# A change to a kernel

A Trainium2 kernel in raw Bass. Each change is traced through the code before it is run; then its result is given, and at the end why.

## The inputs

From the reference program:

~~~python
kernel_name = 'mk_gps_d1_gnn_r8_4f2f99'
~~~

The reference program's inputs, by name, type and shape:

~~~text
x: float32 [12500, 256]
src: int32 [200000]
dst: int32 [200000]
edge_weight: float32 [200000]
L0_gnn_W: float32 [256, 256]
L0_gnn_b: float32 [256]
L0_mix_Wq: float32 [256, 256]
L0_mix_Wkv: float32 [512, 256]
L0_mix_Wproj: float32 [256, 256]
L0_mix_bproj: float32 [256]
L0_ffn_Wg: float32 [256, 8]
L0_ffn_bg: float32 [8]
L0_ffn_bias: float32 [8]
L0_ffn_W1: float32 [8, 256, 512]
L0_ffn_b1: float32 [8, 512]
L0_ffn_W2: float32 [8, 512, 256]
L0_ffn_b2: float32 [8, 256]
~~~

## The kernel

This version passes the check below. Parts that the changes do not touch are left out, as marked.

~~~python
from contextlib import ExitStack
from concourse.bass import DynSlice
class Steps:
    def __init__(self, eng, sem):
        self.eng, self.sem, self.base, self.count = eng, sem, 0, 0
    def done(self, instruction):
        instruction.then_inc(self.sem, 1)
        self.count += 1
    def settle(self):
        self.eng.wait_ge(self.sem, self.base + self.count)
    def mark(self):
        return self.base + self.count
# ... lines 13 to 15 left out
        self.before, self.per_turn = self.count, per_turn
        self.base, self.count = turn * per_turn + self.before, 0
    def leave(self, turns):
        assert self.count == self.per_turn, (self.count, self.per_turn)
        self.base, self.count = 0, self.before + turns * self.per_turn
# ... lines 21 to 24 left out
def gps_layer(nc, x, src, dst, edge_weight, gnn_W, gnn_b, mix_Wq, mix_Wkv, mix_Wproj, mix_bproj,
# ... lines 26 to 28 left out
    F32, BF16, I32 = mybir.dt.float32, mybir.dt.bfloat16, mybir.dt.int32
    ALU, ACT, AX = mybir.AluOpType, mybir.ActivationFunctionType, mybir.AxisListType.X
    ds = bass.ds
    Offset = bass.IndirectOffsetOnAxis
    P = 128
    N, C = x.shape
    E = src.shape[0]
    KC = C // P
    NB = -(-N // P)
    LAST = N - (NB - 1) * P
    PAIRS = NB // 2
    HEADS, HD = 8, 32
    EXPERTS, _, HID = ffn_W1.shape
    KH = HID // P
    EPS = 1e-5
    NG = -(-E // P)
    GC = 21
    K = -(-NG // GC)
    NGP = K * GC
    SEG = -(-NG // P)
# ... lines 49 to 53 left out
    STEP = 3
    M = K // STEP
    GS = STEP * GC
    CG = GC * P
    R = 32
    G8 = 8
    PER = R // G8
    SLOTS = P * R
    PIECES = 4
    PAD = 1 << 14
    assert NB * 2 * (G8 - 1) + CG <= SLOTS and K % STEP == 0 and NCOL >= NGP and M % 5 == 0 and TAIL_REST
    SET, RING = 4, 4
# ... lines 66 to 72 stand in the diff
    TB = 2 * TURN
    TURNS = PAIRS // TURN
    TURNS_1 = TURNS * 3 // 7
    HALF_PAIRS = [TURNS_1 * TURN, (TURNS - TURNS_1) * TURN]
    HALF_BEGIN = [0, HALF_PAIRS[0]]
    NBX = 2 * max(HALF_PAIRS)
    TX = [-(-((4 * n * P + EXPERTS * (P - 1)) // P) // 4) * 4 for n in HALF_PAIRS]
    TXS = sum(TX)
    XPP = 2
    G1, GROUPS = TX[0] // 4, TXS // 4
    SPARE = 2
    BACK = HALF_PAIRS[0] - SPARE
    assert PAIRS % TURN == 0 and max(TX) <= P * XPP and G1 + 1 + BACK < GROUPS and SPARE == 2 and HALF_PAIRS[1] % 4 == 0
# ... lines 86 to 92 stand in the diff
    y_sorted = [nc.dram_tensor("y_sorted0", (TX[0] * P, C), F32, kind="Internal").ap()]
    NB2 = 2 * HALF_PAIRS[1]
    y_token = nc.dram_tensor("y_token", (2 * NB2 * P + 4 * P, C), F32, kind="Internal").ap()
    number_sorted = nc.dram_tensor("number_sorted", (P * TX[1], 1), I32, kind="Internal").ap()
    acc_dram = nc.dram_tensor("acc_dram", (P, 2 * SPARE * C), F32, kind="Internal").ap()
    with ExitStack() as whole:
        def sem(name):
            return whole.enter_context(nc.semaphore(name))
        def sb(name, shape, dtype, scope=whole):
            return scope.enter_context(nc.sbuf_tensor(name, shape, dtype))
        ident = sb("ident", [P, P], F32)
        tri = sb("tri", [P, P], BF16)
        ones_bf = sb("ones_bf", [P, P], BF16)
# ... lines 106 to 111 left out
        tiles_f = sb("tiles_f", [P, 4], F32)
        sorting = ExitStack()
        record_0 = sb("record_0", [P, NCOL, 2], I32, sorting)
        rank_g = sb("rank_g", [P, NCOL], BF16, sorting)
        block_g = sb("block_g", [P, NCOL, 2], BF16, sorting)
        counts = sb("counts", [P, K, GC, 2], F32, sorting)
        place_f = sb("place_f", [P, K, GC, 2], F32, sorting)
        place_i = sb("place_i", [P, K, GC, 2], I32, sorting)
# ... lines 120 to 128 stand in the diff
        slot_group = sb("slot_group", [P, STEP, PER], F32, sorting)
        placed = sb("placed", [P, 4, P], BF16, sorting)
        number_fill = sb("number_fill", [P, TX[1]], I32, sorting)
        zeros_list = sb("zeros_list", [P, 4 * C], F32, sorting)
        tri_f = sb("tri_f", [P, P], F32, sorting)
        diff_f = sb("diff_f", [P, P], F32, sorting)
        ident_s = sb("ident_s", [P, P], BF16, sorting)
        half_mask = sb("half_mask", [P, 2], BF16, sorting)
# ... lines 137 to 152 left out
        onehot = sb("onehot", [P, 2, GS, NB], BF16, counting)
        counting.close()
        rows = sb("rows", [P, STEP, CG], BF16, sorting)
        hot_t = sb("hot_t", [P, STEP, CG], BF16, sorting)
# ... lines 157 to 163 stand in the diff
        iota_n = sb("iota_n", [P, P], F32, early)
        ident_bf = sb("ident_bf", [P, P], BF16, early)
        records = sb("records", [P, TC, 3], I32, early)
        tile_row = sb("tile_row", [1, TC], I32, early)
        gather_stage = sb("gather_stage", [P, RING, SET, 3], I32, early)
# ... lines 169 to 173 left out
        ctx_t = sb("ctx_t", [P, KC, P], F32, early)
        ksum = sb("ksum", [P, C], F32, early)
        mix_w = sb("mix_w", [P, KC, C], F32, early)
# ... lines 177 to 186 stand in the diff
        bias_in = sb("bias_in", [P, 2, C], F32, inputs)
        inputs.close()
        attention = ExitStack()
# ... lines 190 to 241 left out
        bank = [whole.enter_context(nc.psum_tensor(f"bank{i}", [P, 512], F32)) for i in range(8)]
        s_const = sem("s_const")
# ... lines 244 to 250 left out
        s_zeroed = sem("s_zeroed")
        s_blank = sem("s_blank")
# ... lines 253 to 265 left out
        s_runs = sem("s_runs")
        s_left = sem("s_left")
        s_jump = sem("s_jump")
# ... lines 269 to 273 left out
        s_looked = sem("s_looked")
        s_found = sem("s_found")
        s_dest = sem("s_dest")
# ... lines 277 to 285 stand in the diff
        s_past = sem("s_past")
        s_tile_psum = sem("s_tile_psum")
        s_tile_row = sem("s_tile_row")
# ... lines 289 to 353 left out
        spare_back = w1[:, LAST_SLOTS:LAST_SLOTS + SPARE, :, :].rearrange("p s a n -> p s (a n)").rearrange(
            "p s (u k c) -> p s u k c", u=2, k=2)
# ... lines 356 to 367 stand in the diff
        def _(sp):
            sp.wait_ge(s_const, 1)
            for tile, arr in ((src_i, src), (dst_i, dst), (w_in, edge_weight.bitcast(I32))):
# ... lines 371 to 373 left out
                sp.dma_start(tile[0:TAIL_FULL, FULL_SEG, :],
                             arr[whole_rows:whole_rows + TAIL_FULL * P].rearrange("(p j) -> p j", j=P)).then_inc(s_edges, 16)
# ... lines 376 to 400 stand in the diff
                bring_rows(c)
# ... lines 402 to 417 stand in the diff
            sp.wait_ge(s_late, 1)
            sp.dma_start(acc[0:LAST, NB - 1, :], x[(NB - 1) * P:N, :]).then_inc(s_x, 16)
# ... lines 420 to 425 left out
            sp.wait_ge(s_records, len(PARTS))
# ... lines 427 to 448 left out
            def load_experts(half):
                sp.dma_start(xtile_row[:, :, half * TX[0]:half * TX[0] + TX[half]],
                             xtile_dram[half, :, 0:TX[half]].unsqueeze(0)).then_inc(s_xtile_row[half], 16)
# ... lines 452 to 474 left out
            sp.dma_start(numbers[:, :], number_sorted.rearrange("(p t) a -> p (t a)", p=P)).then_inc(s_numbers, 16)
# ... lines 476 to 483 left out
            for slot in range(2):
                sp.wait_ge(s_y_out[slot], TX[1] // 2 * 16)
# ... lines 486 to 496 left out
        def _(pool):
            steps = Steps(pool, s_pool)
            pool.memset(src_i[:, SEG - 1, :], NB * P)
            pool.memset(dst_i[:, SEG - 1, :], 0)
            pool.memset(w_in[:, SEG - 1, :], 0).then_inc(s_const, 1)
            pool.memset(zeros_list[:, :], 0.0).then_inc(s_const, 1)
            pool.iota(number_fill[:, :], [[0, TX[1] // 4], [P, 4]], base=2 * NB2 * P, channel_multiplier=1)
            pool.iota(iota_b[:, :], [[1, NB]], base=0, channel_multiplier=0, allow_small_or_imprecise_dtypes=True)
            pool.iota(iota_q[:, :], [[1, P]], base=0, channel_multiplier=0, allow_small_or_imprecise_dtypes=True)
            pool.iota(row_no[:, :], [[1, 1]], base=0, channel_multiplier=1, allow_small_or_imprecise_dtypes=True)
            pool.iota(slot_group[:, :, :], [[0, STEP], [1, PER]], base=0, channel_multiplier=PER,
                      allow_small_or_imprecise_dtypes=True)
            pool.memset(eps_col[:, :], EPS)
            pool.memset(counts[:, :, :, :], 0.0)
            steps.done(pool.memset(half_mask[:, :], 1.0))
            steps.done(pool.memset(ones_bf[:, :], 1.0))
            steps.done(pool.memset(ident[:, :], 0.0))
            steps.done(pool.memset(tri_f[:, :], 1.0))
            steps.settle()
            pool.affine_select(out=half_mask[:, 0:1], in_=half_mask[:, 0:1], pattern=[[0, 1]], compare_op=ALU.is_ge,
                               fill=0.0, base=P // 2 - 1, channel_multiplier=-1)
            pool.affine_select(out=tri[:, :], in_=ones_bf[:, :], pattern=[[1, P]], compare_op=ALU.is_gt,
                               fill=0.0, base=0, channel_multiplier=-1)
            pool.affine_select(out=tri_f[:, :], in_=tri_f[:, :], pattern=[[1, P]], compare_op=ALU.is_gt,
                               fill=0.0, base=0, channel_multiplier=-1)
            steps.done(pool.affine_select(out=ident[:, :], in_=ident[:, :], pattern=[[-1, P]], compare_op=ALU.not_equal,
                                          fill=1.0, base=0, channel_multiplier=1))
            steps.settle()
            pool.tensor_copy(ident_s[:, :], ident[:, :])
            pool.affine_select(out=diff_f[:, :], in_=ident[:, :], pattern=[[-1, P]], compare_op=ALU.not_equal,
# ... lines 527 to 545 stand in the diff
            steps.done(pool.tensor_copy(ident_bf[:, :], ident[:, :]))
            steps.settle()
            pool.engine_nop().then_inc(s_late, 1)
            pool.iota(iota_n[:, :], [[1, P]], base=0, channel_multiplier=0, allow_small_or_imprecise_dtypes=True)
# ... lines 550 to 552 left out
            pool.affine_select(out=row_ok[:, 1, :], in_=row_ok[:, 1, :], pattern=[[0, P]], compare_op=ALU.is_ge,
                               fill=0.0, base=LAST - 1, channel_multiplier=-1)
            heads = head_mask[:, :].rearrange("p (h d) -> p h d", d=HD)
            steps.done(pool.affine_select(out=heads, in_=heads, pattern=[[-HD, P // HD], [0, HD]],
                                          compare_op=ALU.is_ge, fill=0.0, base=0, channel_multiplier=1))
            steps.settle()
            steps.done(pool.affine_select(out=heads, in_=heads, pattern=[[HD, P // HD], [0, HD]],
                                          compare_op=ALU.is_ge, fill=0.0, base=HD - 1, channel_multiplier=-1))
# ... lines 561 to 565 left out
            def gather_set(slot):
                pass_gate()
                for j in range(SET):
                    pool.indirect_dma_start(
                        out=message[:, slot, j, :], out_offset=None, in_=h_table,
                        in_offset=Offset(ap=gather_stage[:, slot, j, 0:1], axis=0)).then_inc(s_message[slot], 16)
# ... lines 572 to 584 left out
            pool.iota(iota_x[:, :], [[1, XPP]], base=0, channel_multiplier=XPP,
                      allow_small_or_imprecise_dtypes=True).then_inc(s_const, 1)
# ... lines 587 to 589 left out
            def scatter_rows(half, slot):
                for u in range(2):
                    for k in range(2):
                        pool.indirect_dma_start(
                            out=x_sorted[half], out_offset=Offset(ap=pos_stage[:, slot, u, k:k + 1], axis=0),
                            in_=moving[half][:, slot, u, :], in_offset=None).then_inc(s_sent[half][slot], 16)
# ... lines 596 to 603 left out
            def send_2(i, turn, slot, first=False):
# ... lines 605 to 618 left out
                for u in range(2):
                    for k in range(2):
                        pool.indirect_dma_start(
                            out=number_sorted, out_offset=Offset(ap=number_pos[:, slot, 0, u, k:k + 1], axis=0),
                            in_=number_pos[:, slot, 1, u, k:k + 1], in_offset=None).then_inc(s_sent[1][slot], 16)
# ... lines 624 to 635 left out
            pool.wait_ge(s_blank, 48)
# ... lines 637 to 651 left out
            def scatter_y(group, j):
                pool.wait_ge(s_fy, group * 4 + (j + 1))
                pass_gate()
                pool.indirect_dma_start(
                    out=y_token, out_offset=Offset(ap=number_stage[:, j:j + 1], axis=0),
                    in_=fy[:, j % 2, :], in_offset=None).then_inc(s_y_out[j % 2], 16)
            def fetch_1(i):
# ... lines 659 to 661 left out
                for k in range(2):
                    for u in range(2):
                        pool.indirect_dma_start(
                            out=spare[:, k * 2 + u, :], out_offset=None, in_=y_sorted[0],
                            in_offset=Offset(ap=pos_stage[:, 0, u, k:k + 1], axis=0)).then_inc(s_back_1, 16)
            def store_1(i):
                at = pool.snap(i + SPARE)
# ... lines 669 to 672 left out
            for slot in range(2):
                pool.wait_ge(s_fy_out[slot], TX[0] // 2 * 16)
# ... lines 675 to 699 left out
            for slot in range(2):
                pool.wait_ge(s_y_out[slot], TX[1] // 2 * 16)
            for pair in range(SPARE):
                stage_pos(pair, pair)
                steps.settle()
                for u in range(2):
                    for k in range(2):
                        pool.indirect_dma_start(
                            out=spare_back[:, pair, u, k, :], out_offset=None, in_=y_sorted[0],
                            in_offset=Offset(ap=pos_stage[:, pair, u, k:k + 1], axis=0)).then_inc(s_spare_back, 16)
# ... lines 710 to 715 stand in the diff
                act.activation(block_g[:, 4 * P * r:4 * P * r + n, :],
                               bank[7 - r % 2][:, 0:n].unsqueeze(2).to_broadcast([P, n, 2]), ACT.Copy).then_inc(s_block_g, 1)
            act.wait_ge(s_const, 3)
            by_group = counts[:, :, :, :].rearrange("p k g h -> p (k g) h")
            for k in range(-(-M // BANK_BATCHES)):
                first, last = k * BANK_BATCHES, min((k + 1) * BANK_BATCHES, M)
                act.wait_ge(s_hots_read, last)
                act.activation(by_group[0:NB, first * GS:last * GS, :].rearrange("p g h -> p (g h)"),
                               bank[k][0:NB, 0:2 * GS * (last - first)], ACT.Copy).then_inc(s_counts, 1)
            words_bf = record_0[:, :, :].rearrange("p g w -> p (g w)").bitcast(BF16).rearrange("p (g c) -> p g c", c=PIECES)
            for i in range(TURNED):
                act.wait_ge(s_turned, i + 1)
                ps = bank[7 - 2 * (i % 2)]
                if i < SEG:
                    act.activation(words_bf[:, i * P:(i + 1) * P, :], ps[:, :].rearrange("p (c t) -> p t c", c=PIECES),
                                   ACT.Copy).then_inc(s_turned_out, 1)
                else:
                    a = (i - SEG) * 4 * P
                    n = min(4 * P, NCOL - a)
                    act.activation(rank_g[:, a:a + n], ps[:, 0:n], ACT.Copy, scale=0.5).then_inc(s_turned_out, 1)
# ... lines 736 to 745 stand in the diff
            for i in range(4):
                act.wait_ge(s_wt_psum, i + 1)
                ps = bank[2 + i][:, :].rearrange("p (k a n) -> p k a n", k=KC, a=2)
                into = [w_cat[:, :, 3 * C:4 * C], w_cat[:, :, C:2 * C], w_cat[:, :, 2 * C:3 * C], wp_t[:, :, :]][i]
                act.activation(into.rearrange("p k (a n) -> p k a n", a=2), ps, ACT.Copy).then_inc(s_wt, 1)
            act.wait_ge(s_var, TURNS)
            act.activation(rstd[:, :], row_mean[:, :, 1], ACT.Sqrt, bias=eps_col[:, :]).then_inc(s_std, 1)
            def project(g, slot, first=False):
                act.wait_ge(s_xt_psum, g + 1)
                act.activation(xn_t[:, slot, :, :].rearrange("p k n -> p (k n)"), bank[2][:, :], ACT.Copy).then_inc(s_xt, 1)
# ... lines 756 to 792 left out
            def copy_qt(g, slot, first=False):
# ... lines 794 to 796 left out
                act.activation(xn_t[:, slot, :, :].rearrange("p k n -> p (k n)"), bank[2][:, :], ACT.Copy).then_inc(s_qt, 1)
# ... lines 798 to 842 left out
            def copy_x(t, slot, first=False):
# ... lines 844 to 846 left out
                act.activation(fx_t[:, slot, :, :].rearrange("p k n -> p (k n)"), bank[slot][:, 0:C], ACT.Copy).then_inc(s_fxt, 1)
# ... lines 848 to 886 left out
            act.dma_start(out[(NB - 2) * P:(NB - 1) * P, :], result[:, end, 0, :]).then_inc(s_out[end], 16)
            act.dma_start(out[(NB - 1) * P:N, :], result[0:LAST, end, 1, :]).then_inc(s_out[end], 16)
# ... lines 889 to 893 left out
        def _(pe):
            pe.wait_ge(s_const, 3)
            pe.wait_ge(s_block, 1)
            for r in range(-(-SEG // 4)):
                if r >= 2:
                    pe.wait_ge(s_block_g, r - 1)
                for i in range(min(4, SEG - 4 * r)):
                    seg = 4 * r + i
# ... lines 902 to 905 left out
            for b in range(M):
# ... lines 907 to 909 left out
                for g in range(GS):
                    at = 2 * (b % BANK_BATCHES * GS + g)
# ... lines 912 to 916 left out
            for i in range(TURNED):
# ... lines 918 to 926 left out
                else:
                    if i == SEG:
                        pe.wait_ge(s_rank, 1)
                    for u in range(min(4, SEG - 4 * (i - SEG))):
                        seg = 4 * (i - SEG) + u
# ... lines 932 to 937 left out
            nc.tensor.matmul(bank[0][:, 0:1], tri_f[:, :], tiles_f[:, 0:1], start=True, stop=True).then_inc(s_first, 1)
            pe.wait_ge(s_runs, 1)
            nc.tensor.matmul(bank[1][:, 0:K], tri_f[:, :], run_f[:, 4, :], start=True, stop=True).then_inc(s_left, 1)
            pe.wait_ge(s_jump, 1)
            nc.tensor.matmul(bank[2][:, 0:K], diff_f[:, :], run_f[:, 7, :], start=True, stop=True).then_inc(s_jump_psum, 1)
            def look(m):
                if m:
                    pe.wait_ge(s_found, m)
                nc.tensor.matmul(bank[4][:, 0:4 * GS].rearrange("p (g c) -> p g c", c=4), ident_s[:, :],
                                 rank_g[:, m * GS:(m + 1) * GS].unsqueeze(2).to_broadcast([P, GS, 4]),
                                 start=True, stop=True, skip_group_check=True)
                for c in range(STEP):
                    pe.wait_ge(s_hot_t, m * STEP + c + 1)
                    for g in range(GC):
                        at = 4 * (c * GC + g)
                        nc.tensor.matmul(bank[4][:, at:at + 4], hot_t[0:NB, c, g * P:(g + 1) * P],
                                         place_bf[0:NB, m * STEP + c, g, :, :].rearrange("p h c -> p (h c)"),
# ... lines 955 to 962 stand in the diff
                if c >= 2:
                    pe.wait_ge(s_placed_out, c - 1)
# ... lines 965 to 972 left out
            for m in range(M):
                if m + 1 < M:
                    look(m + 1)
# ... lines 976 to 994 stand in the diff
            pe.wait_ge(s_wload, 16 * 6)
            for i in range(4):
                for k in range(KC):
                    for a in range(2):
# ... lines 999 to 1023 left out
            def context(g, slot, first=False, final=False):
                pe.wait_ge(s_kq, g * 2 + 1)
                for u in range(2):
# ... lines 1027 to 1031 left out
                    last = nc.tensor.matmul(bank[7][:, C:2 * C], ok, k_act[:, slot, u, :], start=False, stop=True,
                                            skip_group_check=True)
# ... lines 1034 to 1123 left out
            def count_tokens(half):
                pe.wait_ge(s_route, half * 2 + 1)
                cols = 2 * HALF_PAIRS[half]
# ... lines 1127 to 1204 left out
        def _(dve):
            steps = Steps(dve, s_dve)
            V = nc.vector
            dve.wait_ge(s_const, 1)
# ... lines 1209 to 1218 left out
            dve.wait_ge(s_const, 3)
# ... lines 1220 to 1276 left out
            run = run_n[:, 0, :]
# ... lines 1278 to 1290 left out
            steps.done(V.tensor_copy(run_i[:, 0, :], run_f[:, 0, :]))
            steps.settle()
            V.tensor_copy(tiles_f[:, 0:1], tiles_i[:, :]).then_inc(s_tiles, 1)
            steps.done(V.tensor_single_scalar(run_i[:, 1, :], run_i[:, 0, :], G8 - 1, ALU.bitwise_and))
            steps.done(V.tensor_single_scalar(run_i[:, 2, :], run_i[:, 0, :], 3, ALU.logical_shift_right))
            steps.settle()
            steps.done(V.tensor_copy(run_f[:, 1, :], run_i[:, 1, :]))
# ... lines 1298 to 1309 stand in the diff
            dve.wait_ge(s_left, 1)
            steps.done(V.tensor_copy(run_f[:, 5, :], bank[1][:, 0:K]))
            steps.settle()
            V.scalar_tensor_tensor(run_f[:, 7, :], run_f[:, 2, :], tiles_f[:, 1:2], run_f[:, 5, :],
                                   ALU.add, ALU.subtract).then_inc(s_jump, 1)
            steps.done(V.scalar_tensor_tensor(run_f[:, 6, :], run_f[:, 5, :], float(G8), run_f[:, 1, :], ALU.mult, ALU.add))
            for i in range(PER):
                steps.done(V.tensor_scalar(dest_i[:, :, i], run_f[:, 5, :], float(PER - 1 - i), None, ALU.add))
            steps.settle()
            steps.done(V.tensor_tensor(place_f[:, :, :, 0], place_f[:, :, :, 0],
                                       run_f[:, 6, :].unsqueeze(2).to_broadcast([P, K, GC]), ALU.add))
            steps.done(V.tensor_single_scalar(dest_i[:, :, :], dest_i[:, :, :], 2, ALU.logical_shift_right))
# ... lines 1322 to 1342 left out
            pairs_q = iota_q[:, :].rearrange("p (n u) -> p n u", u=2).unsqueeze(1)
            def find_rows(c):
                dve.wait_ge(s_rows[c % STEP], 16 * (c // STEP + 1))
                V.tensor_scalar(hot_t[0:NB, c % STEP, :], rows[0:NB, c % STEP, :], row_no[0:NB, :], None,
                                ALU.is_equal).then_inc(s_hot_t, 1)
# ... lines 1348 to 1359 stand in the diff
                steps.done(V.tensor_reduce(dest_f[:, :, :], jump, AX, ALU.add))
                at = steps.mark()
                if ahead:
                    find_rows(m * STEP + STEP)
                steps.reach(at)
                steps.done(V.tensor_copy(pos_i[:, 0, :], pos_f[:, :]))
                V.tensor_tensor(dest_i[:, m * STEP:(m + 1) * STEP, :], dest_f[:, :, :], slot_group[:, :, :], ALU.add).then_inc(s_dest, 1)
# ... lines 1367 to 1369 left out
                at = steps.mark()
# ... lines 1371 to 1378 left out
                at = steps.mark()
# ... lines 1380 to 1383 left out
            def hot_words(c, hot_r_made=None):
# ... lines 1385 to 1388 left out
                steps.done(V.tensor_tensor(hot_q[:, i, :, :].rearrange("p g (n u) -> p g n u", u=2),
                                           pairs_q.to_broadcast([P, GC, P // 2, 2]),
                                           q_pair[:, mine, :].unsqueeze(2).to_broadcast([P, GC, P // 2, 2]), ALU.is_equal))
                if i == 0:
                    steps.reach(hot_r_made)
                V.tensor_tensor(hot_w[:, i, :, :, :], hot_r[:, mine, :].unsqueeze(3).to_broadcast([P, GC, R, 2]),
# ... lines 1395 to 1402 stand in the diff
                steps.done(V.tensor_tensor(hot_r[:, :, :].rearrange("p g (n u) -> p g n u", u=2),
                                           pairs_q[:, :, 0:R // 2, :].to_broadcast([P, GS, R // 2, 2]),
                                           r_pair[:, :, :].unsqueeze(2).to_broadcast([P, GS, R // 2, 2]), ALU.is_equal))
                made = steps.mark()
                for c in range(STEP):
# ... lines 1408 to 1417 stand in the diff
                steps.settle()
                steps.done(V.tensor_copy(records[:, part, 1].bitcast(F32), fa))
                steps.settle()
                steps.done(V.tensor_scalar(fa, w2_i, (1 << 13) - 1, 3, ALU.bitwise_and, ALU.logical_shift_left))
                steps.settle()
                steps.done(V.tensor_tensor(fb, fb, fa, ALU.bitwise_or))
                steps.settle()
                steps.done(V.tensor_scalar(fa, w2_i, 16, 16, ALU.logical_shift_right, ALU.logical_shift_left))
                steps.settle()
                V.tensor_tensor(records[:, part, 2], fb, fa, ALU.bitwise_or).then_inc(s_records, 1)
# ... lines 1428 to 1434 stand in the diff
            def gather_stats(first_block):
                steps.settle()
# ... lines 1437 to 1450 left out
            def invert_std(nth, first_block, count, n):
                dve.wait_ge(s_std, nth)
# ... lines 1453 to 1517 left out
            def scale_q(g, slot, first=False):
# ... lines 1519 to 1533 left out
                V.tensor_tensor(xn[:, :, :].rearrange("p u (h d) -> p (u h) d", d=HD),
                                q_out[:, slot, :, :].rearrange("p u (h d) -> p (u h) d", d=HD),
                                den[:, 2, :].unsqueeze(2).to_broadcast([P, 2 * HEADS, HD]), ALU.mult).then_inc(s_qn, 1)
# ... lines 1537 to 1554 left out
            dve.wait_ge(s_tile_row, -(-TC // 512))
# ... lines 1556 to 1633 left out
            dve.wait_ge(s_const, 4)
# ... lines 1635 to 1757 left out
            def add_b2(t, slot, expert, first=False, second_half=False):
                dve.wait_ge(s_fy_psum, t + 1)
                if second_half:
                    dve.wait_ge(s_y_out[slot], (t - slot) * 8 - TX[0] * 8)
# ... lines 1762 to 1847 left out
~~~

## The check

Each version is built for the chip and then run in the instruction-level simulator with its race detector on. The run must end, and the outputs must be finite and agree with the reference within bounds. A version can fail by a data race, a semaphore race, a deadlock, NaN or inf, wrong values, a read of memory that it has not written, or a refusal by the build. The simulator fills memory that was never written with NaN and refuses most reads of bytes that still belong to an earlier tile.

## Change 1, to the kernel above

~~~diff
--- before.py
+++ after.py
@@ -66,7 +66,8 @@
     TT = -(-((NG * P + NB * (P - 1)) // P) // SET) * SET
     RSEG = -(-TT // P)
     TC = RSEG * P
-    LT = TC + SLOTS // P
+    LIST = 1 << (TC * P // G8 + SLOTS // G8 - 1).bit_length()
+    PART_MAX = 5
     TSETS = TT // SET
     TURNS_G = TSETS // RING
     TURN = 7
@@ -86,7 +87,7 @@
     assert KC * HID == KH * C and NB % 4 == 2 and KC == 2 and 4 * C == 1024 and HID == 512
     h_table = nc.dram_tensor("h_table", (NB * P, C), F32, kind="Internal").ap()
     q_dram = nc.dram_tensor("q_dram", (PAIRS, P, 2 * C), F32, kind="Internal").ap()
-    lists = [nc.dram_tensor(f"list{i}", (LT * P // G8, G8 * PIECES), BF16, kind="Internal").ap() for i in range(2)]
+    lists = nc.dram_tensor("lists", (G8 * LIST, G8 * PIECES), BF16, kind="Internal").ap()
     block_dram = nc.dram_tensor("block_dram", (NCOL * P,), BF16, kind="Internal").ap()
     xtile_dram = nc.dram_tensor("xtile_dram", (2, 2, P * XPP), I32, kind="Internal").ap()
     x_sorted = [nc.dram_tensor(f"x_sorted{i}", (TX[i] * P, C), F32, kind="Internal").ap() for i in range(2)]
@@ -120,9 +121,9 @@
         place_bf = sb("place_bf", [P, K, GC, 2, 2], BF16, sorting)
         run_n = sb("run_n", [P, 3, K], F32, sorting)
         run_i = sb("run_i", [P, 4, K], I32, sorting)
-        run_f = sb("run_f", [P, 8, K], F32, sorting)
+        run_f = sb("run_f", [P, 9, K], F32, sorting)
         first_q = sb("first_q", [P, K, PER, 2], BF16, sorting)
-        jump_bf = sb("jump_bf", [P, K, 2], BF16, sorting)
+        jump_bf = sb("jump_bf", [P, K, 4], BF16, sorting)
         tiles_i = sb("tiles_i", [P, 1], I32, sorting)
         dest_i = sb("dest_i", [P, K, PER], I32, sorting)
         dest_f = sb("dest_f", [P, STEP, PER], F32, sorting)
@@ -157,7 +158,7 @@
         hot_q = sb("hot_q", [P, STEP, GC, P], BF16, sorting)
         hot_r = sb("hot_r", [P, GS, R], BF16, sorting)
         hot_w = sb("hot_w", [P, STEP, GC, R, 2], F32, sorting)
-        from_q = sb("from_q", [P, STEP * PER, P], BF16, sorting)
+        from_q = sb("from_q", [P, STEP * PER, P + 2], BF16, sorting)
         sorting.close()
         acc = sb("acc", [P, NB, C], F32)
         early = ExitStack()
@@ -177,10 +178,11 @@
         xn = sb("xn", [P, 2, C], F32, early)
         newton = sb("newton", [P, NB], F32, early)
         inputs = ExitStack()
-        read_back = sb("read_back", [P, 4, 2, P, PIECES], BF16, inputs)
+        read_back = sb("read_back", [P, 2, G8, P * PIECES], BF16, inputs)
+        joined = sb("joined", [P, 2, P, PIECES], BF16, inputs)
         found = sb("found", [P, TC, 2], I32, inputs)
-        found_a = sb("found_a", [P, TC], I32, inputs)
-        found_b = sb("found_b", [P, TC], I32, inputs)
+        found_a = sb("found_a", [P, PART_MAX * P], I32, inputs)
+        found_b = sb("found_b", [P, PART_MAX * P], I32, inputs)
         iota_tile = sb("iota_tile", [P, TC], F32, inputs)
         past_tile = sb("past_tile", [P, TC], BF16, inputs)
         w_nat = sb("w_nat", [P, 8, C], F32, inputs)
@@ -277,9 +279,11 @@
         s_hot_w = sem("s_hot_w")
         s_placed = sem("s_placed")
         s_placed_out = sem("s_placed_out")
-        s_listed = [sem(f"s_listed{i}") for i in range(2)]
+        s_listed = [sem(f"s_listed{i}") for i in range(4)]
         s_late = sem("s_late")
-        s_read_back = [sem(f"s_read_back{i}") for i in range(4)]
+        s_read_back = [sem(f"s_read_back{i}") for i in range(2)]
+        s_join_psum = sem("s_join_psum")
+        s_joined = sem("s_joined")
         s_back_psum = sem("s_back_psum")
         s_back_out = sem("s_back_out")
         s_records = sem("s_records")
@@ -356,12 +360,11 @@
         result = w1[:, LAST_SLOTS + SPARE:EXPERTS, :, :].rearrange("p s a n -> p (s a n)").rearrange(
             "p (s u c) -> p s u c", u=2, c=C)
         block = whole.enter_context(nc.Block())
-        LISTED = [64 * (K - K // 2), 64 * (K // 2)]
+        LISTED = [64 * len(range(i, K, 4)) for i in range(4)]
         PARTS = [(0, 1), (1, 4), (4, 8), (8, RSEG)]
         x_full = x[0:(NB - 1) * P, :].rearrange("(b p) c -> p b c", p=P)
         XCUT = [0, NB // 4, NB // 2, NB - 1]
         N_EDGE_LOADS = 9
-        N_ZERO = 2 * -(-(LT * P * PIECES // P) // (8 * C))
         TURNED = SEG + -(-SEG // 4)
         BANK_BATCHES = 512 // (2 * GS)
         @block.sync
@@ -376,25 +379,17 @@
                 sp.dma_start(tile[TAIL_FULL:TAIL_FULL + 1, FULL_SEG, 0:TAIL_REST],
                              arr[whole_rows + TAIL_FULL * P:E].rearrange("(a j) -> a j", a=1)).then_inc(s_edges, 16)
             sp.wait_ge(s_const, 2)
-            for one in lists:
-                wide = one.rearrange("(p t) c -> p (t c)", p=P)
-                cols = LT * G8 * PIECES * P // G8 // P
-                for a in range(0, cols, 8 * C):
-                    b = min(a + 8 * C, cols)
-                    sp.dma_start(wide[:, a:b], zeros_list[:, :].bitcast(BF16)[:, 0:b - a]).then_inc(s_zeroed, 16)
+            for h in range(G8):
+                wide = lists[h * LIST:h * LIST + TC * P // G8, :].rearrange("(p t) c -> p (t c)", p=P)
+                sp.dma_start(wide.rearrange("p (n c) -> p n c", c=2 * C),
+                             zeros_list[:, 0:C].bitcast(BF16).unsqueeze(1).to_broadcast([P, TC * PIECES // (2 * C), 2 * C])).then_inc(s_zeroed, 16)
             sp.wait_ge(s_block, 1)
             sp.dma_start(block_dram.rearrange("(s p j) -> p s j", p=P, j=P),
                          block_a[:, :, :].rearrange("p (s h) j -> p s (h j)", h=2)).then_inc(s_block_dram, 16)
-            sp.wait_ge(s_const, 3)
-            for half in range(2):
-                sp.dma_start(x_sorted[half].rearrange("(p t) c -> p t c", p=P),
-                             zeros_list[:, 0:C].unsqueeze(1).to_broadcast([P, TX[half], C])).then_inc(s_blank, 16)
-            sp.dma_start(number_sorted.rearrange("(p t) a -> p (t a)", p=P), number_fill[:, :]).then_inc(s_blank, 16)
             sp.wait_ge(s_block_dram, 16)
             def bring_rows(c):
                 sp.dma_start(rows[0:NB, c % STEP, :],
                              block_dram[c * CG:(c + 1) * CG].partition_broadcast(NB)).then_inc(s_rows[c % STEP], 16)
-            sp.wait_ge(s_blank, 48)
             sp.wait_ge(s_hots_read, M)
             sp.wait_ge(s_turned, TURNED)
             for c in range(STEP):
@@ -402,16 +397,17 @@
             for c in range(STEP, K):
                 sp.wait_ge(s_hot_t, c - STEP + 1)
                 bring_rows(c)
-            for i in range(2):
+            sp.wait_ge(s_blank, 48)
+            for i in range(4):
                 sp.wait_ge(s_listed[i], LISTED[i])
+            by_list = lists.rearrange("(h r) c -> h r c", h=G8)
             def bring_list(seg):
-                for i in range(2):
-                    sp.dma_start(read_back[:, seg % 4, i, :, :].rearrange("p s c -> p (s c)"),
-                                 lists[i][seg * P * P // G8:(seg + 1) * P * P // G8, :].rearrange(
-                                     "(t g) c -> t (g c)", t=P)).then_inc(s_read_back[seg % 4], 16)
+                sp.dma_start(read_back[:, seg % 2, :, :],
+                             by_list[:, seg * P * P // G8:(seg + 1) * P * P // G8, :].rearrange(
+                                 "h (t g) c -> t h (g c)", t=P)).then_inc(s_read_back[seg % 2], 16)
             for seg in range(RSEG):
-                if seg >= 4:
-                    sp.wait_ge(s_back_psum, seg - 3)
+                if seg >= 2:
+                    sp.wait_ge(s_join_psum, seg - 1)
                 bring_list(seg)
             for a, b in zip(XCUT[:-1], XCUT[1:]):
                 sp.dma_start(acc[:, a:b, :], x_full[:, a:b, :]).then_inc(s_x, 16)
@@ -527,19 +523,16 @@
                                fill=-1.0, base=1, channel_multiplier=1).then_inc(s_const, 1)
             def pass_gate():
                 pool.sem_inc(s_passed, 1)
-            pool.wait_ge(s_zeroed, 16 * N_ZERO)
+            pool.wait_ge(s_zeroed, 16 * G8)
             for c in range(K):
                 pool.wait_ge(s_placed_out, c + 1)
                 pool.wait_ge(s_dest, c // STEP + 1)
-                if c >= 2:
-                    pool.wait_ge(s_listed[c % 2], 64 * (c // 2))
                 pass_gate()
                 for i in range(PER):
                     pool.indirect_dma_start(
-                        out=lists[c % 2], out_offset=Offset(ap=dest_i[:, c, i:i + 1], axis=0),
-                        in_=placed[:, c % 4, i * G8 * PIECES:(i + 1) * G8 * PIECES], in_offset=None,
-                        compute_op=ALU.add).then_inc(s_listed[c % 2], 16)
-            for i in range(2):
+                        out=lists, out_offset=Offset(ap=dest_i[:, c, i:i + 1], axis=0),
+                        in_=placed[:, c % 4, i * G8 * PIECES:(i + 1) * G8 * PIECES], in_offset=None).then_inc(s_listed[c % 4], 16)
+            for i in range(4):
                 pool.wait_ge(s_listed[i], LISTED[i])
             pool.iota(iota_tile[:, :], [[1, TC]], base=0, channel_multiplier=0, allow_small_or_imprecise_dtypes=True)
             pool.memset(acc[:, NB - 1, :], 0.0)
@@ -710,6 +703,11 @@
         @block.scalar
         def _(act):
             steps = Steps(act, s_act)
+            act.wait_ge(s_const, 3)
+            for half in range(2):
+                act.dma_start(x_sorted[half].rearrange("(p t) c -> p t c", p=P),
+                              zeros_list[:, 0:C].unsqueeze(1).to_broadcast([P, TX[half], C])).then_inc(s_blank, 16)
+            act.dma_start(number_sorted.rearrange("(p t) a -> p (t a)", p=P), number_fill[:, :]).then_inc(s_blank, 16)
             for r in range(-(-SEG // 4)):
                 n = min(4, SEG - 4 * r) * P
                 act.wait_ge(s_block_psum, r + 1)
@@ -736,10 +734,19 @@
             for c in range(K):
                 act.wait_ge(s_placed, c + 1)
                 if c >= 4:
-                    act.wait_ge(s_listed[c % 2], 64 * (c // 2 - 1))
+                    act.wait_ge(s_listed[c % 4], 64 * (c // 4))
                 act.activation(placed[:, c % 4, :], bank[2 + c % 2][:, 0:P], ACT.Copy).then_inc(s_placed_out, 1)
             found_bf = found[:, :, :].rearrange("p t w -> p (t w)").bitcast(BF16).rearrange("p (t c) -> p t c", c=PIECES)
+            def join(seg):
+                act.wait_ge(s_join_psum, seg + 1)
+                if seg >= 2:
+                    act.wait_ge(s_back_psum, seg - 1)
+                act.activation(joined[:, seg % 2, :, :].rearrange("p s c -> p (s c)"), bank[6 + seg % 2][:, :],
+                               ACT.Copy).then_inc(s_joined, 1)
+            join(0)
             for seg in range(RSEG):
+                if seg + 1 < RSEG:
+                    join(seg + 1)
                 act.wait_ge(s_back_psum, seg + 1)
                 act.activation(found_bf[:, seg * P:(seg + 1) * P, :],
                                bank[4 + seg % 2][:, :].rearrange("p (c t) -> p t c", c=PIECES), ACT.Copy).then_inc(s_back_out, 1)
@@ -955,8 +962,13 @@
                                          start=False, stop=True, skip_group_check=True)
                 pe.wait_ge(s_from_q, m + 1)
                 for i in range(STEP * PER):
-                    last = nc.tensor.matmul(bank[4][:, C + 2 * i:C + 2 * i + 2], from_q[:, i, :], jump_bf[:, m * STEP + i // PER, :],
-                                            start=True, stop=True, skip_group_check=True)
+                    c, u = i // PER, i % PER
+                    at = C + 3 * i
+                    nc.tensor.matmul(bank[4][:, at:at + 3], from_q[:, i, 2:P + 2], jump_bf[:, m * STEP + c, 0:3],
+                                     start=True, stop=False, skip_group_check=True)
+                    next_run = from_q[:, i - 1, 2:P + 2] if u else from_q[:, i + PER - 1, 1:P + 1]
+                    last = nc.tensor.matmul(bank[4][:, at + 2:at + 3], next_run, jump_bf[:, m * STEP + c, 3:4],
+                                            start=False, stop=True, skip_group_check=True)
                 last.then_inc(s_looked, 1)
             def place(c):
                 pe.wait_ge(s_hot_w, c + 1)
@@ -976,19 +988,29 @@
                 for c in range(STEP):
                     place(m * STEP + c)
             pe.wait_ge(s_late, 1)
+            def join(seg):
+                pe.wait_ge(s_read_back[seg % 2], 16 * (seg // 2 + 1))
+                if seg >= 2:
+                    pe.wait_ge(s_joined, seg - 1)
+                for h in range(G8):
+                    last = nc.tensor.matmul(bank[6 + seg % 2][:, :], ident_bf[:, :], read_back[:, seg % 2, h, :],
+                                            start=(h == 0), stop=(h == G8 - 1))
+                last.then_inc(s_join_psum, 1)
+            join(0)
             for seg in range(RSEG):
-                pe.wait_ge(s_read_back[seg % 4], 32 * (seg // 4 + 1))
+                if seg + 1 < RSEG:
+                    join(seg + 1)
+                pe.wait_ge(s_joined, seg + 1)
                 if seg >= 2:
                     pe.wait_ge(s_back_out, seg - 1)
                 for c in range(PIECES):
-                    for i in range(2):
-                        last = nc.tensor.matmul(bank[4 + seg % 2][:, c * P:(c + 1) * P], read_back[:, seg % 4, i, :, c],
-                                                ident_bf[:, :], start=(i == 0), stop=(i == 1))
+                    last = nc.tensor.matmul(bank[4 + seg % 2][:, c * P:(c + 1) * P], joined[:, seg % 2, :, c],
+                                            ident_bf[:, :], start=True, stop=True)
                 last.then_inc(s_back_psum, 1)
             pe.wait_ge(s_past, 1)
             for i in range(-(-TC // 512)):
                 n = min(512, TC - 512 * i)
-                nc.tensor.matmul(bank[[6, 7, 0, 1][i]][0:1, 0:n], ones_bf[0:NB, 0:1], past_tile[0:NB, 512 * i:512 * i + n],
+                nc.tensor.matmul(bank[i][0:1, 0:n], ones_bf[0:NB, 0:1], past_tile[0:NB, 512 * i:512 * i + n],
                                  start=True, stop=True).then_inc(s_tile_psum, 1)
             pe.wait_ge(s_back_out, RSEG)
             pe.wait_ge(s_late, 2)
@@ -1298,12 +1320,16 @@
             steps.done(V.tensor_copy(run_f[:, 2, :], run_i[:, 2, :]))
             steps.settle()
             steps.done(V.tensor_tensor(run_f[:, 3, :], run_f[:, 1, :], run, ALU.add))
+            steps.done(V.tensor_scalar(run_f[:, 8, :], run, 1.0, float(LIST), ALU.min, ALU.mult))
             steps.settle()
             steps.done(V.tensor_scalar(run_i[:, 3, :], run_f[:, 3, :], float(G8 - 1), None, ALU.add))
             steps.settle()
             steps.done(V.tensor_single_scalar(run_i[:, 3, :], run_i[:, 3, :], 3, ALU.logical_shift_right))
             steps.settle()
-            V.tensor_copy(run_f[:, 4, :], run_i[:, 3, :]).then_inc(s_runs, 1)
+            steps.done(V.tensor_tensor(jump_bf[:, :, 2], run_f[:, 8, :], run_f[:, 1, :], ALU.mult))
+            V.scalar_tensor_tensor(run_f[:, 4, :], run_f[:, 8, :], 1.0 / LIST, run_i[:, 3, :], ALU.mult, ALU.mult).then_inc(s_runs, 1)
+            steps.settle()
+            steps.done(V.tensor_scalar(jump_bf[:, :, 3], jump_bf[:, :, 2], -1.0, None, ALU.mult))
             dve.wait_ge(s_first, 1)
             steps.done(V.tensor_scalar(tiles_f[:, 1:2], bank[0][:, 0:1], float(P // G8), None, ALU.mult))
             steps.done(V.tensor_tensor(tiles_f[:, 2:3], bank[0][:, 0:1], tiles_f[:, 0:1], ALU.add))
@@ -1348,12 +1374,12 @@
             def find_runs(m):
                 n = STEP * PER
                 first = first_q[:, m * STEP:(m + 1) * STEP, :, :].rearrange("p k i u -> p (k i) u")
-                V.tensor_tensor(from_q[:, :, :].rearrange("p i (n u) -> p i n u", u=2), pairs_q.to_broadcast([P, n, P // 2, 2]),
+                V.tensor_tensor(from_q[:, :, 2:P + 2].rearrange("p i (n u) -> p i n u", u=2), pairs_q.to_broadcast([P, n, P // 2, 2]),
                                 first.unsqueeze(2).to_broadcast([P, n, P // 2, 2]), ALU.is_ge).then_inc(s_from_q, 1)
             def found_step(m, ahead):
                 dve.wait_ge(s_looked, m + 1)
                 look = bank[4][:, 0:4 * GS].rearrange("p (g h c) -> p g h c", h=2, c=2)
-                jump = bank[4][:, C:C + 2 * STEP * PER].rearrange("p (k i c) -> p k i c", k=STEP, c=2)
+                jump = bank[4][:, C:C + 3 * STEP * PER].rearrange("p (k i c) -> p k i c", k=STEP, c=3)
                 for h in range(2):
                     half = slice(h * P // 2, (h + 1) * P // 2)
                     steps.done(V.tensor_reduce(pos_f[half, :], look[half, :, h, :], AX, ALU.add))
@@ -1395,8 +1421,10 @@
                                 record_0[:, c * GC:(c + 1) * GC, :].bitcast(F32).unsqueeze(2).to_broadcast([P, GC, R, 2]),
                                 ALU.mult).then_inc(s_hot_w, 1)
             dve.wait_ge(s_turned_out, TURNED)
+            steps.done(V.memset(from_q[:, :, 0:2], 0.0))
             for c in range(STEP):
                 find_rows(c)
+            steps.settle()
             find_runs(0)
             for m in range(M):
                 found_step(m, m + 1 < M)
@@ -1408,10 +1436,12 @@
                     hot_words(m * STEP + c, made)
             dve.wait_ge(s_late, 1)
             V.tensor_scalar(past_tile[:, :], iota_tile[:, :], tiles_f[:, 2:3], None, ALU.is_ge).then_inc(s_past, 1)
-            for a, b in PARTS:
+            for nth, (a, b) in enumerate(PARTS):
                 dve.wait_ge(s_back_out, b)
+                if nth:
+                    dve.wait_ge(s_records, nth)
                 part = slice(a * P, b * P)
-                w1_i, w2_i, fa, fb = found[:, part, 0], found[:, part, 1], found_a[:, part], found_b[:, part]
+                w1_i, w2_i, fa, fb = found[:, part, 0], found[:, part, 1], found_a[:, 0:(b - a) * P], found_b[:, 0:(b - a) * P]
                 steps.done(V.tensor_single_scalar(records[:, part, 0], w1_i, (1 << 14) - 1, ALU.bitwise_and))
                 steps.done(V.tensor_scalar(fa, w1_i, 19, P - 1, ALU.logical_shift_right, ALU.bitwise_and))
                 steps.done(V.tensor_scalar(fb, w1_i, 16, 7, ALU.logical_shift_right, ALU.bitwise_and))
@@ -1428,7 +1458,7 @@
             for i in range(-(-TC // 512)):
                 n = min(512, TC - 512 * i)
                 dve.wait_ge(s_tile_psum, i + 1)
-                V.tensor_scalar(tile_row[:, 512 * i:512 * i + n], bank[[6, 7, 0, 1][i]][0:1, 0:n], float(NB - 1), float(C),
+                V.tensor_scalar(tile_row[:, 512 * i:512 * i + n], bank[i][0:1, 0:n], float(NB - 1), float(C),
                                 ALU.min, ALU.mult).then_inc(s_tile_row, 1)
             def block_stats(first_block, j):
                 steps.done(V.bn_stats(stats[:, j, :], acc[:, ds(first_block + j, 1), :].rearrange("p a c -> p (a c)")))
~~~

### Trace

1. Inventory, in diff order.
- Constants: `LT` goes; `LIST` (a power of two) and `PART_MAX = 5` come.
- `lists` becomes one DRAM tensor of `G8 * LIST` rows of 32 bf16.
- `run_f` 8 to 9 rows, `jump_bf` 2 to 4 columns, `from_q` gains two leading columns.
- `read_back` becomes [P,2,8,512], `joined` is new, `found_a/found_b` shrink.
- Semaphores: `s_listed` x4, `s_read_back` x2, new `s_join_psum`, `s_joined`. `LISTED` is redone, `N_ZERO` goes.
- SP: eight zeroing DMAs; the blank fills leave; `s_blank` is waited later; new `bring_list`.
- Pool: plain scatter, no `s_listed` wait before it.
- ACT: issues the blank fills, waits `s_listed[c % 4]`, gains `join`.
- PE: three jump columns plus a subtracting matmul; `join` in banks 6/7; tile sums move from banks 6,7,0,1 to 0,1,2,3.
- DVE: `run_f[8]`, `jump_bf` 2/3, memset of `from_q`, wait on `s_records`, tile-row bank.

2. Sizes. NB is a multiple of 14 with NB % 4 == 2, and the SLOTS assert allows at most 98. PARTS ends in (8, RSEG), so RSEG is at least 9 and TC at least 1152. PART_MAX fits RSEG up to 13. RSEG = 13 gives TC = 1664, TC*16 + 512 = 27136, LIST = 32768. The largest offset, 7*32768, is exact in bf16.

3. Zeroing. Each list part is 26624 rows, viewed as 128 partitions of 208*32 = 6656 elements = 13*512. The broadcast has 1664*4//512 = 13 copies. Eight DMAs give 128 = 16*G8. Rows read back stop at TC*16, all zeroed.

4. Does a plain write lose a shared row? `from_q[:, i, 2:]` is [4q+u >= R_b]. For u > 0 the subtracted operand is row i-1, which is slot row s-1; for u = 0 it is row i+3 shifted one column, 4(q-1)+3, again s-1. So column 2 yields LIST*residue only when s == R_b. A run's first row goes to list residue, its later rows to list 0. The owner of list h in a row is the run starting at position h, and list 0's owner is the run holding position 0. Runs of 8 at residue 3 therefore do not collide. Empty runs have `run_f[8]` = 0, hence no row and no offset. Values close.

5. Slot rows past the last run. Their base comes from the last partition, `tiles_f[:,1]` minus `run_f[5]`, so (if the hidden starts are zero for empty blocks) every chunk writes its zero tail from the same row of list 0. Formerly chunks c and c+1 used different tensors and c waited for c-2. Now chunk c waits only, through ACT, for c-4: `s_listed[c % 4], 64 * (c // 4)`. Chunks c to c+3 can write the same tail rows unordered. The bytes are all zero, so values survive, but this is an unordered write-after-write in DRAM; the Trainium skill says nothing orders DMAs across the 16 engines.

6. `jump_bf` and `from_q` hazards. `run_f[8]` is settled before use; column 3 follows a settle after column 2. The memset of columns 0:2 is settled before `find_runs(0)`. The next `find_runs` follows `s_looked`, incremented by the last subtracting matmul. These are ordered.

7. Bank 4 written bits. Columns run 256 to 291. Each `start=True` clears the bank's bits and sets its three columns; the immediate `start=False` adds to the third. The PSUM page of the Trainium skill says bits clear, not data, so earlier columns stay. The reduction over c=3 is right.

8. Scatter counts. K = 75 gives 19,19,19,18 chunks: LISTED = 1216,1216,1216,1152. c=4 waits 64 on index 0, c=74 waits 18*64 on index 2; each equals everything issued before. `placed[:, c%4]` is safe.

9. Blank fills now come from ACT after `s_const` 3. Is `zeros_list` overwritten before `s_blank` 48? Pool writes `acc[:, NB-1, :]` without that wait. With NB = 98, that row starts 99328 bytes into the reused region; the listed sorting tensors put `zeros_list` near 83 KB to 87 KB. The early and inputs tensors lie above acc. SP's `acc[:, a:b, :]` loads come after `sp.wait_ge(s_blank, 48)`. No overlap is found.

10. Join pipeline. SP at seg=2 waits `s_join_psum` 1. PE join(2) waits `s_joined` 1; ACT join(2) waits `s_back_psum` 1. PE order is join(0), join(1), back(0), join(2), back(1); ACT order is join(0), join(1), out(0), join(2). Every wait points backwards, up to seg = 12. `start=(h == 0)` opens each group. One nonzero term per position keeps the sum exact. `read_back` slots have one DMA in flight each. Net growth in this scope is 8192+2048-8192 = 2 KiB; no total can be formed.

11. `found_a/found_b` reuse: `dve.wait_ge(s_records, nth)` covers the last reader of the preceding part.

12. Tile sums. PE writes `bank[i][0:1, 0:n]` for i = 0,1,2 at least (TC > 1024), and 3 at TC = 1664. DVE reads them only after all four record parts. What does PE do next? `pe.wait_ge(s_back_out, RSEG)`, `pe.wait_ge(s_late, 2)`, `pe.wait_ge(s_wload, 16 * 6)`, then the weight transposes, whose results ACT reads as `bank[2 + i]`, i = 0..3. So bank 2 is rewritten, 512 columns wide, partition 0 included.

13. Is DVE's read of bank 2 before that? PE waits on no `s_tile_row` in the printed lines. `s_back_out` RSEG is the same event that lets DVE begin its last part, ahead of the tile-row reads. `s_late` and `s_wload` are a Pool mark and weight loads; their second increment and issue site are left out. The old choice 6,7,0,1 kept clear of banks 2 to 5. Now PE's write into bank 2 (and 3) and DVE's read of the tile sum appear unordered. The PSUM page calls a TensorE write against a VectorE read of one bank and quadrant a collision; a lost tile sum would also give wrong block numbers.

14. Weighing. Strongest is the unordered PE write and DVE read on banks 2/3, met after the lists. The DRAM tail overlap of step 5 comes earlier if indirect destinations are tracked row by row. Both have the same nature. Only a hidden order through `s_wload` or `s_late` would save the banks. The forecast is a data race.

Verdict before the run: it fails with a data race (chance of passing: 30 in 100).

### Result

The version failed with a data race.

~~~text
RaceCondition: Single-core race (core 0)
WRITE(lists) without proper synchronization with prior op WRITE(lists) that updates s_listed0 to 16, but this WRITE only waited on s_listed0 >= 0. Both are SDMA packets (numbered per (queue, engine) ring, over the whole run, in the order their producers registered them): prior is packet #0 on SWDGE queue 0 (qPoolDynamic) engine 15; current is packet #4 on SWDGE queue 0 (qPoolDynamic) engine 10: different SDMA engines of one queue, and nothing but a waited semaphore orders packets across engines. Remedy: wait the earlier DMA's semaphore before issuing the later one, or keep every packet of one  [cut]
Prior Instruction I-499 :  PL DMACopy out=[dt.bfloat16@lists_set:[[32, 262144], [1, 32]]] in=[dt.bfloat16@placed_set:[[512, 128], [1, 32]], dt.int32@dest_i_set:[[300, 128], [1, 1]], R[Pool_last_index_497]] queue=qPoolDynamic mode=Copy oob_is_err=True cce_op=AluOpType.bypass single_packet=False ant_dge_precooked=False  update:S[s_listed0]+=16
Current Instruction I-514 :  PL DMACopy out=[dt.bfloat16@lists_set:[[32, 262144], [1, 32]]] in=[dt.bfloat16@placed_set+128:[[512, 128], [1, 32]], dt.int32@dest_i_set+4:[[300, 128], [1, 1]], R[Pool_last_index_512]] queue=qPoolDynamic mode=Copy oob_is_err=True cce_op=AluOpType.bypass single_packet=False ant_dge_precooked=False  update:S[s_listed1]+=16
~~~

## Trying a fix

Step 5 found it. I-499 is chunk 0, I-514 chunk 1 (`placed` +128, `dest_i` +4), both i = 0; `s_listed0` 16 is I-499's. Each chunk needs its own tail rows, keeping scatters overlapped. Steps 12 and 13's bank reuse, likely unordered too, is mended; the message is cut.

~~~diff
--- before.py
+++ after.py
@@ -1011,5 +1011,5 @@
             for i in range(-(-TC // 512)):
                 n = min(512, TC - 512 * i)
-                nc.tensor.matmul(bank[i][0:1, 0:n], ones_bf[0:NB, 0:1], past_tile[0:NB, 512 * i:512 * i + n],
+                nc.tensor.matmul(bank[[6, 7, 0, 1][i]][0:1, 0:n], ones_bf[0:NB, 0:1], past_tile[0:NB, 512 * i:512 * i + n],
                                  start=True, stop=True).then_inc(s_tile_psum, 1)
             pe.wait_ge(s_back_out, RSEG)
@@ -1331,4 +1331,9 @@
             steps.settle()
             steps.done(V.tensor_scalar(jump_bf[:, :, 3], jump_bf[:, :, 2], -1.0, None, ALU.mult))
+            steps.settle()
+            tails = jump_bf[:, :, 2].rearrange("p (n f) -> p n f", f=5)
+            for i in range(1, 5):
+                steps.done(V.scalar_tensor_tensor(tails[:, :, i], ident[:, P - 1:P].to_broadcast([P, K // 5]),
+                                                  float(i * LIST), tails[:, :, i], ALU.mult, ALU.add))
             dve.wait_ge(s_first, 1)
             steps.done(V.tensor_scalar(tiles_f[:, 1:2], bank[0][:, 0:1], float(P // G8), None, ALU.mult))
@@ -1459,5 +1464,5 @@
                 n = min(512, TC - 512 * i)
                 dve.wait_ge(s_tile_psum, i + 1)
-                V.tensor_scalar(tile_row[:, 512 * i:512 * i + n], bank[i][0:1, 0:n], float(NB - 1), float(C),
+                V.tensor_scalar(tile_row[:, 512 * i:512 * i + n], bank[[6, 7, 0, 1][i]][0:1, 0:n], float(NB - 1), float(C),
                                 ALU.min, ALU.mult).then_inc(s_tile_row, 1)
             def block_stats(first_block, j):
~~~

Partition 127 holds no block, so its column 2 moves only tail rows, to list c % 5; column 3 stays zero there. Chunk c already follows chunk c-4 through ACT, hence also c-5. Offsets to 4 * `LIST` are exact and in range, and K divides by 5. Banks 6 and 7 are free once `s_joined` is waited. The broadcast operand, left-out lines near `jump_bf`, or a later hidden race could still fail it. Chance of passing: 76 in 100.

The patched version passed the check.

The run confirms that separate tail regions end the reported fault; the patched version was not run on a chip. The patch cures it without a new wait between scatters, so their overlap stays. The try's "Each chunk needs its own tail rows" is too strong: five regions are shared by c % 5. Chunk c reuses the region of chunk c-5, and ACT waits for chunk c-5 before it copies chunk c-1, so the reuse is ordered. The return to banks 6, 7, 0, 1 takes back the change's bank choice; it rests on left-out lines and was not tested alone.

## Why change 1 failed

Neighbouring chunks scatter their unused slot rows to the same tail rows of list 0, and chunk 1 waits for no completion of chunk 0. Nothing but a waited semaphore orders packets across engines; the message and the Trainium skill's DMA page both say so. The version before the change had two tensors and `pool.wait_ge(s_listed[c % 2], 64 * (c // 2))`, so two writes to one tail row were either in different tensors or ordered.

On a chip, both writes likely carry zeros onto zeroed rows, so only the checker objects; part of the index code is unprinted.

The trace in hindsight. Step 5 decided it: it named the same tail rows in list 0 for neighbouring chunks and the missing wait for chunk c-2. It depended on hidden run starts, and the results support it. Step 14 is false in "Strongest is the unordered PE write and DVE read on banks 2/3": the reported fault is the `lists` write, at chunks 0 and 1, well before those banks. Its other clause, "comes earlier if indirect destinations are tracked row by row", fits the message. The failing run did not reach the bank doubt of step 13, and the patched version moves the tile sums off banks 2 and 3, so neither run settles it. The message confirms K = 75 (300/4) and LIST = 32768 (262144/8). Step 9's "near 83 KB to 87 KB" was an estimate; NCOL is unprinted.

To carry over. When accumulating scatters into alternating tensors become plain scatters into one, work out where unused slots land as well as real rows, and check that chunks in flight together write disjoint rows, or that the later chunk waits for the earlier one's completion.
